# A change to a kernel

A Trainium2 kernel in raw Bass. Each change is traced through the code before it is run; then its result is given, and at the end why.

## The inputs

From the reference program:

~~~python
kernel_name = 'mk_vit_tower_d2_tok_img768_r4_d709d2'
~~~

The reference program's inputs, by name, type and shape:

~~~text
x: float32 [64, 3, 64, 64]
L0_tok_gamma: float32 [3840]
L0_tok_beta: float32 [3840]
L0_tok_W: float32 [3840, 192]
L0_tok_b: float32 [192]
L0_attn_qkv_w: float32 [576, 192]
L0_attn_qkv_b: float32 [576]
L0_attn_out_w: float32 [192, 192]
L0_attn_out_b: float32 [192]
L0_ffn_router_w: float32 [192, 8]
L0_ffn_router_b: float32 [8]
L0_ffn_w1: float32 [8, 192, 288]
L0_ffn_b1: float32 [8, 288]
L0_ffn_w2: float32 [8, 288, 192]
L0_ffn_b2: float32 [8, 192]
L1_attn_ln1_w: float32 [192]
L1_attn_ln1_b: float32 [192]
L1_attn_ln2_w: float32 [192]
L1_attn_ln2_b: float32 [192]
L1_attn_decay: float32 [192]
L1_attn_first: float32 [192]
L1_attn_Wk_a: float32 [192, 192]
L1_attn_Wv_a: float32 [192, 192]
L1_attn_Wr_a: float32 [192, 192]
L1_attn_Wo_a: float32 [192, 192]
L1_attn_Wk_f: float32 [768, 192]
L1_attn_Wv_f: float32 [192, 768]
L1_attn_Wr_f: float32 [192, 192]
L1_ffn_Wg: float32 [8, 192]
L1_ffn_bg: float32 [8]
L1_ffn_Wqkv: float32 [576, 192]
L1_ffn_bqkv: float32 [576]
L1_ffn_Wproj: float32 [192, 192]
L1_ffn_bproj: float32 [192]
L1_ffn_A: float32 [8, 16, 192]
L1_ffn_ba: float32 [8, 16]
L1_ffn_Bm: float32 [8, 576, 16]
L1_ffn_bb: float32 [8, 576]
~~~

## The kernel

This version passes the check below. Parts that the changes do not touch are left out, as marked.

~~~python
from contextlib import ExitStack
import numpy as np
import concourse.bass as bass
from concourse import mybir
F32 = mybir.dt.float32
F16 = mybir.dt.float16
ALU = mybir.AluOpType
ACT = mybir.ActivationFunctionType
AX = mybir.AxisListType.X
P = 128
C = 192
CB = C - P
SEQ = 16
NT = 8
TOK = NT * P
HALF = TOK // 2
# ... lines 17 to 20 left out
E = 8
HID = 288
NCH = E * HID // P
# ... lines 24 to 28 left out
WS = 16.0
# ... lines 30 to 32 left out
K_ID = 0
# ... lines 34 to 38 left out
K_N = K_TRI + E * E
C_QB0, C_B1, C_LN1WA, C_LN1WB, C_LN1BA, C_LN1BB, C_LN2WA, C_LN2WB, C_LN2BA, C_LN2BB, C_DECA, C_DECB, \
    C_FIRA, C_FIRB, C_BA, C_QB1 = 0, 5, 23, 24, 25, 26, 27, 28, 29, 30, 31, 32, 33, 34, 35, 36
C_N = 41
R_OUT, R_RT, R_PJ, R_GT, R_N = 0, C, C + E, 2 * C + E, 2 * C + 2 * E
LATE = {}
_at = 0
for _name, _width in (("kvr", 3 * C), ("wo", C), ("kf", KF), ("wr", C), ("gate", E), ("la", P),
                      ("qkv1", 3 * C), ("proj", C)):
    LATE[_name] = _at
    _at += _width
LATE_N = _at
EARLY = {"qkv0": 0, "out0": 3 * C, "router": 4 * C}
# ... lines 52 to 57 stand in the diff
        self.latest, self.count, self.total = {}, {}, 0
    def add(self, name, bank=None, by=None, at=None, counted=True):
        if bank is None:
            bank = self.total % 8
        self.bank[name] = bank
        self.before[name] = self.latest.get(bank)
        self.latest[bank] = name
        by = by or f"bank_free{bank}"
        self.count[by] = at or self.count.get(by, 0) + 1
        self.release[name] = (by, self.count[by])
        if counted:
            self.total += 1
            self.done[name] = self.total
def plan_fills():
    f = Fills()
    f.add("beta")
    for t in range(NT + 1):
        if t < NT:
            f.add(("tokT", t, 0))
            f.add(("tokT", t, 1), by="tokx_ready")
# ... lines 78 to 80 left out
        for pr in range(4):
# ... lines 82 to 85 left out
    def attention(a, hf):
        for s in SLOTS:
            f.add(("qkv", a, hf, s[0]), by="qkv_ready")
        for pr in range(2):
            f.add(("st", a, hf, pr), by="st_ready")
        for hl in range(2):
            for g in range(4):
                f.add(("va", a, hf, hl, g), by="v_dve_ready" if g % 2 == 0 else "v_act_ready")
            for g in range(2):
                f.add(("vb", a, hf, hl, g), by="v_act_ready")
            if hl == 0:
                for pr in range(2):
                    f.add(("s", a, hf, pr))
        for pr in range(2):
            f.add(("pt", a, hf, pr), by="pt_ready")
        for pr in range(2):
            f.add(("ot", a, hf, pr), by="ot_ready")
        for pr in range(2):
            f.add(("pj", a, hf, pr))
    norm("attn0")
    for hf in range(2):
# ... lines 107 to 121 stand in the diff
            f.add((n, part), by="kvr_ready")
    for pr in range(4):
        f.add(("wo", pr))
    norm("mix2")
    for hf in range(2):
        for m in range(6):
            f.add(("kf", hf, m), by="relu_ready")
        for pr in range(2):
            f.add(("r", hf, pr), by="tanh_ready")
# ... lines 131 to 133 left out
    for hf in range(2):
        f.add(("ce", hf))
        f.add(("la", hf), by="hw_ready", at=2 * hf + 1)
        attention(1, hf)
    return f
PHASES = ("attn0", "moe", "mix1", "mix2", "attn1")
def build(nc, tok_x, tok_w, tok_wh, tok_g, tok_bt, tok_b, early, moe1, moe2, moe_b2, late, full, cols, rows, consts,
          out):
    f = plan_fills()
    with ExitStack() as ctx:
        def sb(name, shape, dt=F32):
            return ctx.enter_context(nc.sbuf_tensor(name, shape, dt))
        def sem(name):
            return ctx.enter_context(nc.semaphore(name))
        H = sb("H", [P, NT, C])
        K = sb("K", [P, K_N])
        col = sb("col", [P, C_N])
# ... lines 151 to 166 left out
        gat = sb("gat", [P, 6, NT, E])
# ... lines 168 to 173 left out
        b2s = sb("b2s", [E, C])
# ... lines 175 to 178 left out
        R = sb("R", [P, 14 * RW])
        Q = sb("Q", [P, 6144])
        PS = ctx.enter_context(nc.psum_tensor("PS", [P, 8, 512], F32))
        def bank(name):
            return PS[:, f.bank[name], :]
# ... lines 184 to 203 left out
        raw_m2 = T[:, 0:NCH * C]
        m1a = R[:, 16384:16384 + M1].bitcast(F16).rearrange("p (l n) -> p l n", l=2)
        m1b = R[:, 16384 + M1:16384 + 2 * M1].bitcast(F16).rearrange("p (l n) -> p l n", l=2)
        m2 = sb("m2", [P, 2, NCH * C], F16)
        def qv(at, n):
            return Q[:, at:at + n].bitcast(F16)
        pairs = {"QA": qv(0, 512), "KA": qv(512, 512), "VA": qv(1024, 512), "KVB": qv(1536, 512), "QB": qv(2048, 512)}
        pairs = {k: v.rearrange("p (l n) -> p l n", l=2) for k, v in pairs.items()}
        ST = Q[:, 2560:3584].rearrange("p (r t k n) -> p r t k n", r=2, t=2, k=2)
        SM = Q[:, 3584:4352].rearrange("p (r h j) -> p r h j", r=2, j=SEQ)
        PT = Q[:, 4352:5376].bitcast(F16).rearrange("p (l t k n) -> p l t k n", l=2, t=4, k=2)
# ... lines 215 to 228 stand in the diff
        sy_bl = Q[:, 1280:1536].bitcast(F16)
        kfr = [Q[:, 1536 + 512 * i:2048 + 512 * i] for i in range(2)]
        kfs = [R[:, 512 * i:512 + 512 * i] for i in range(2)]
        kfh = Q[:, 3072:4608].bitcast(F16).rearrange("p (m n) -> p m n", m=6)
        kfl = Q[:, 4608:6144].bitcast(F16).rearrange("p (m n) -> p m n", m=6)
        tr_ = R[:, 2048:2048 + 768].rearrange("p (r n) -> p r n", r=2)
        uu = R[:, 3072:3072 + 768].rearrange("p (r n) -> p r n", r=2)
        xt_f = R[:, 4096:4096 + 2048].rearrange("p (r t k n) -> p r t k n", r=4, t=2, k=2)
        crep1 = R[:, 19456:20480].rearrange("p (t n) -> p t n", t=NT)
# ... lines 238 to 244 left out
        loaded = {n: sem("in_" + n) for n in ("consts", "cols", "tokw", "tokg", "early", "moe", "late", "full", "b2")}
        x_in = [sem(f"x_in{i}") for i in range(3)]
        out_done = sem("out_done")
        psum_filled = sem("psum_filled")
        bank_free = [sem(f"bank_free{i}") for i in range(8)]
        const_ready = sem("const_ready")
        cols_ready = sem("cols_ready")
        dve_step = sem("dve_step")
        act_step = sem("act_step")
# ... lines 254 to 258 left out
        hi_ready = sem("hi_ready")
# ... lines 260 to 264 left out
        wlo = sem("wlo")
        qkv_ready = sem("qkv_ready")
        bd_ready = sem("bd_ready")
        st_ready = sem("st_ready")
        v_act_ready = sem("v_act_ready")
        v_dve_ready = sem("v_dve_ready")
        smax_ready = sem("smax_ready")
        gmax_ready = sem("gmax_ready")
        exp_ready = sem("exp_ready")
        p_ready = sem("p_ready")
        pt_ready = sem("pt_ready")
        ot_ready = sem("ot_ready")
# ... lines 277 to 285 stand in the diff
        den_in = sem("den_in")
        den_ready = sem("den_ready")
        sy_ready = sem("sy_ready")
        xf_ready = sem("xf_ready")
        relu_ready = sem("relu_ready")
        sq_ready = sem("sq_ready")
        kf_ready = sem("kf_ready")
        tanh_ready = sem("tanh_ready")
        ce_ready = sem("ce_ready")
        hw_ready = sem("hw_ready")
# ... lines 296 to 302 stand in the diff
        moe_pieces = []
        for a in range(0, M1, 576):
            moe_pieces.append((raw_m1a[:, a:a + 576], m1a[:, 0, a:a + 576], m1a[:, 1, a:a + 576], WS))
        for a in range(0, M1, 576):
            moe_pieces.append((raw_m1b[:, a:a + 576], m1b[:, 0, a:a + 576], m1b[:, 1, a:a + 576], WS))
        for a in range(0, NCH * C, 576):
            moe_pieces.append((raw_m2[:, a:a + 576], m2[:, 0, a:a + 576], m2[:, 1, a:a + 576], WS))
        late_pieces = []
        raw_la = T[:, 0:LATE_N]
# ... lines 312 to 314 left out
        for a, b in late_cuts:
            late_pieces.append((raw_la[:, a:b], late_a[:, 0, a:b], late_a[:, 1, a:b], WS))
            late_pieces.append((raw_lb[:, a:b], late_b[:, 0, a:b], late_b[:, 1, a:b], WS))
        FW = 6 * C
        for a, b, s in ((0, 576, WS), (576, FW, WS), (FW, FW + 576, 1.0), (FW + 576, FULL_N, WS)):
            late_pieces.append((raw_f[:, a:b], fullp[:, 0, a:b], fullp[:, 1, a:b], s))
        NM, NL, N1 = len(moe_pieces), len(late_pieces), 2 * M1 // 576
        @block.sync
        def _(sp):
# ... lines 324 to 332 left out
            sp.dma_start(col[:], cols).then_inc(loaded["cols"], 16)
# ... lines 334 to 336 left out
            sp.dma_start(b2s[:], moe_b2).then_inc(loaded["b2"], 16)
# ... lines 338 to 341 left out
            sp.wait_ge(bank_free[f.bank["beta"]], 1)
            sp.dma_start(T[:, 0:2 * M1], moe1).then_inc(loaded["moe"], 16)
            sp.wait_ge(wlo, N1)
            sp.dma_start(raw_m2, moe2).then_inc(loaded["moe"], 16)
            sp.wait_ge(wlo, NM)
            sp.dma_start(T[:, 0:2 * LATE_N], late).then_inc(loaded["late"], 16)
            sp.wait_ge(wlo, NM + 2 * len(late_cuts))
            sp.dma_start(raw_f, full).then_inc(loaded["full"], 16)
            for pr in range(4):
                sp.wait_ge(h_ready, pr + 1)
                sp.dma_start(out[:, 2 * pr:2 * pr + 2, :], H[:, 2 * pr:2 * pr + 2, :]).then_inc(out_done, 16)
            sp.wait_ge(out_done, 4 * 16)
        @block.gpsimd
        def _(pool):
# ... lines 356 to 364 left out
            def low_part(n, raw, hi, lo):
                pool.wait_ge(whi, n + 1)
                nc.gpsimd.tensor_tensor(lo, raw, hi, ALU.subtract).then_inc(wlo, 1)
# ... lines 368 to 382 left out
            pool.wait_ge(wlo, NM + NL)
            nc.gpsimd.tensor_copy(fullp[64:64 + E, 0, FW + 576:FULL_N],
                                  fullp[64:64 + E, 1, FW + 576:FULL_N]).then_inc(wlo, 1)
            pool.wait_ge(wlo, NM + NL + 1)
# ... lines 387 to 404 left out
        def _(act):
            hn = [0]
            def filled(name):
                act.wait_ge(psum_filled, f.done[name])
            act.wait_ge(loaded["cols"], 48)
            nc.scalar.activation(col16[:], col[:], ACT.Copy, scale=WS).then_inc(cols_ready, 1)
            act.wait_ge(loaded["consts"], 16)
            nc.scalar.activation(id16[:], K[:, K_ID:K_ID + P], ACT.Copy).then_inc(cols_ready, 1)
            for a, b, s in ((R_OUT, C, WS * WS), (R_RT, E, WS), (R_PJ, C, WS * WS), (R_GT, E, WS)):
                nc.scalar.activation(rowh[:, a:a + b], rowr[:, a:a + b], ACT.Copy, scale=s).then_inc(cols_ready, 1)
            act.wait_ge(tokw_ready, 1)
            nc.scalar.activation(wt_hi[:], wf[:], ACT.Copy, scale=WS).then_inc(tokw_ready, 1)
            for t in range(NT):
                for i in range(2):
                    name = ("tokT", t, i)
                    filled(name)
                    if i == 0 and t >= 2:
                        act.wait_ge(psum_filled, f.done[("tok", t - 2)])
                    nc.scalar.activation(tx_hi[t % 2][:, 4 * i:4 * i + 4, :], bank(name), ACT.Copy).then_inc(hi_ready, 1)
                    hn[0] += 1
                if t == 0:
                    act.wait_ge(loaded["early"], 16)
                    nc.scalar.activation(early_a[:, 0, :], raw_early[:, 0], ACT.Copy, scale=WS).then_inc(wearly, 1)
                    nc.scalar.activation(early_b[:, 0, :], raw_early[:, 1], ACT.Copy, scale=WS).then_inc(wearly, 1)
            def high_part(raw, hi, lo, scale):
                nc.scalar.activation(hi, raw, ACT.Copy, scale=scale).then_inc(act_step, 1)
                ast[0] += 1
                nc.scalar.activation(raw, raw, ACT.Copy, scale=scale).then_inc(whi, 1)
            ast = [0]
            def x_high(phase):
                for pr in range(4):
                    name = ("x", phase, pr)
                    filled(name)
                    nc.scalar.activation(X_hi[:, 2 * pr:2 * pr + 2],
                                         bank(name).rearrange("p (t k n) -> p t k n", t=2, k=2),
                                         ACT.Copy).then_inc(hi_ready, 1)
                    hn[0] += 1
            def x_high_affine():
                for pr in range(4):
                    act.wait_ge(xf_ready, xf[0] + 1)
                    xf[0] += 1
                    nc.scalar.activation(X_hi[:, 2 * pr:2 * pr + 2], xt_f[:, pr], ACT.Copy).then_inc(hi_ready, 1)
# ... lines 447 to 449 left out
            def attention(a, hf):
                cb = C_QB0 if a == 0 else C_QB1
                for i, (s, o, m) in enumerate(SLOTS):
                    name = ("qkv", a, hf, s)
                    filled(name)
                    nc.scalar.activation(pairs[s][0:m, 0, :], bank(name)[0:m], ACT.Identity,
                                         bias=col16[0:m, cb + i:cb + i + 1]).then_inc(hi_ready, 1)
                    hn[0] += 1
                for pr in range(2):
# ... lines 459 to 461 left out
                    nc.scalar.activation(ST[:, pr, :, 0], v[:, :, 0], ACT.Copy).then_inc(act_step, 1)
                    nc.scalar.activation(ST[0:CB, pr, :, 1], v[0:CB, :, 1], ACT.Copy).then_inc(st_ready, 1)
                    ast[0] += 1
                for hl in range(2):
                    for g in range(4):
# ... lines 467 to 470 left out
                        nc.scalar.activation(VA[:, hl, 8 * g:8 * g + 8, :],
                                             bank(name).bitcast(F16).rearrange("p (s n) -> p s n", s=8),
                                             ACT.Copy).then_inc(v_act_ready, 1)
                        ev[0] += 1
                    for g in range(2):
                        name = ("vb", a, hf, hl, g)
                        filled(name)
                        nc.scalar.activation(VB[0:CB, hl, 16 * g:16 * g + 16, :],
                                             bank(name)[0:CB].bitcast(F16).rearrange("p (s n) -> p s n", s=16),
                                             ACT.Copy).then_inc(v_act_ready, 1)
# ... lines 481 to 485 left out
                for pr in range(2):
# ... lines 487 to 489 left out
                    nc.scalar.activation(PT[:, 0, 2 * pr:2 * pr + 2, 0], v[:, :, 0], ACT.Copy).then_inc(act_step, 1)
                    ast[0] += 1
                    nc.scalar.activation(PT[0:CB, 0, 2 * pr:2 * pr + 2, 1], v[0:CB, :, 1], ACT.Copy).then_inc(hi_ready, 1)
                    hn[0] += 1
                for pr in range(2):
# ... lines 495 to 497 left out
                    nc.scalar.activation(O_hi[:, 2 * pr:2 * pr + 2, 0], v[:, :, 0], ACT.Copy).then_inc(act_step, 1)
                    ast[0] += 1
                    nc.scalar.activation(O_hi[0:CB, 2 * pr:2 * pr + 2, 1], v[0:CB, :, 1], ACT.Copy).then_inc(hi_ready, 1)
                    hn[0] += 1
            x_high("attn0")
            act.wait_ge(loaded["moe"], 16)
# ... lines 504 to 506 left out
            act.wait_ge(loaded["moe"], 32)
# ... lines 508 to 510 left out
            x_high("moe")
            act.wait_ge(gmax_ready, 1)
            nc.scalar.activation(gat[:, 1], gat[:, 1], ACT.Exp).then_inc(exp_ready, 1)
            lp = [0]
            def late_high():
                if lp[0] < NL:
                    if lp[0] == 0:
                        act.wait_ge(loaded["late"], 16)
                    if lp[0] == 2 * len(late_cuts):
# ... lines 520 to 551 stand in the diff
            for i, n in enumerate("kvr"):
                dst, fn, sc = ((rK, ACT.Copy, 1 / WS), (rV, ACT.Copy, 1 / WS), (rT, ACT.Tanh, 0.5 / WS))[i]
                for part in range(3):
                    name = (n, part)
                    filled(name)
                    nc.scalar.activation(dst[:, 512 * part:512 * part + 512], bank(name), fn, scale=sc).then_inc(kvr_ready, 1)
            for i, (e1, e2) in enumerate(((E1f, E2f), (E1b, E2b))):
                act.wait_ge(rd_ready, i + 1)
                nc.scalar.activation(e2[:, 0:NR], e1[:, 0:NR], ACT.Relu).then_inc(act_step, 1)
                ast[0] += 1
                act.wait_ge(act_step, ast[0])
                nc.scalar.activation(e1[:, 0:NR], e1[:, 0:NR], ACT.Relu, scale=-1.0).then_inc(act_step, 1)
                nc.scalar.activation(e2[:, 0:NR], e2[:, 0:NR], ACT.Exp, scale=-1.0).then_inc(re_ready, 1)
                ast[0] += 1
                act.wait_ge(act_step, ast[0])
                nc.scalar.activation(e1[:, 0:NR], e1[:, 0:NR], ACT.Exp, scale=-1.0).then_inc(re_ready, 1)
            for i, e in enumerate((E1f, E1b, E2f)):
# ... lines 569 to 571 left out
            nc.scalar.activation(sy_ah, E1b[:, 0:TOK], ACT.Copy).then_inc(hi_ready, 1)
            nc.scalar.activation(sy_bh, E1b[:, TOK:NR], ACT.Copy).then_inc(hi_ready, 1)
            hn[0] += 2
            x_high_affine()
            for hf in range(2):
                for m in range(6):
# ... lines 578 to 582 left out
                    nc.scalar.activation(kfr[m % 2], bank(name), ACT.Relu, scale=1 / WS).then_inc(relu_ready, 1)
                    act.wait_ge(sq_ready, n + 1)
                    if hf and m == 0:
                        act.wait_ge(psum_filled, f.done[("kv", 0, 1)])
                    nc.scalar.activation(kfh[:, m], kfs[m % 2], ACT.Copy).then_inc(hi_ready, 1)
                    hn[0] += 1
                for pr in range(2):
                    name = ("r", hf, pr)
                    filled(name)
                    nc.scalar.activation(tr_[:, pr], bank(name)[:, 0:2 * C], ACT.Tanh, scale=0.5 / WS).then_inc(tanh_ready, 1)
            x_high("attn1")
            act.wait_ge(gmax_ready, 2)
            nc.scalar.activation(gat[:, 1], gat[:, 1], ACT.Exp).then_inc(exp_ready, 1)
            for hf in range(2):
# ... lines 597 to 599 left out
                nc.scalar.activation(ceF[:, sl], bank(name), ACT.Copy).then_inc(ce_ready, 1)
                nc.scalar.activation(cstack[0:E, sl], bank(name)[0:E], ACT.Copy).then_inc(act_step, 1)
                nc.scalar.activation(cstack[64:64 + E, sl], bank(name)[0:E], ACT.Copy).then_inc(hi_ready, 1)
                ast[0] += 1
                hn[0] += 1
                act.wait_ge(hw_ready, 2 * hf + 1)
                nc.scalar.activation(hw_hi[:, sl], hwF, ACT.Copy).then_inc(hi_ready, 1)
                hn[0] += 1
                attention(1, hf)
        @block.vector
        def _(dve):
            V = nc.vector
            chain = [0]
            hn = [0]
            nn = [0]
            ev = [0]
            def link(ins):
                ins.then_inc(dve_step, 1)
                chain[0] += 1
# ... lines 619 to 624 stand in the diff
            dve.wait_ge(loaded["consts"], 16)
            wgt = K[:, K_BNW:K_BNW + 30]
            def tok_stats(t):
                dve.wait_ge(x_in[t % 3], 16 * (t // 3 + 1))
                a = 0
                for i, (n, _) in enumerate(GROUPS):
                    ins = V.bn_stats(stats[:, t % 2, 6 * i:6 * i + 6], tok_in[t % 3][:, a:a + n])
                    a += n
                link(ins)
                link(V.tensor_tensor(wstats[:, t % 2], stats[:, t % 2], wgt, ALU.mult))
                V.bn_aggr(mv[:, t], wstats[:, t % 2]).then_inc(var_ready, 1)
            def tok_norm(t):
                dve.wait_ge(rstd_ready, t + 1)
                if t >= 2:
                    dve.wait_ge(psum_filled, f.done[("tokT", t - 2, 1)])
                dst = tx_n[t % 2]
                V.tensor_scalar(dst[:, 0:FEAT], tok_in[t % 3], mv[:, t, 0:1], rstd[:, t:t + 1],
                                ALU.subtract, ALU.mult).then_inc(dve_step, 1)
                chain[0] += 1
                V.tensor_scalar(dst[:, FEAT:1024], tok_in[t % 3][:, FEAT - 64:FEAT], mv[:, t, 0:1], rstd[:, t:t + 1],
                                ALU.subtract, ALU.mult).then_inc(tokn_ready, 1)
            def tok_low(t):
                for i in range(2):
# ... lines 648 to 650 left out
                    if i == 0:
                        V.tensor_tensor(tx_lo[t % 2][:, 0:4, :], b, tx_hi[t % 2][:, 0:4, :],
                                        ALU.subtract).then_inc(bank_free[f.bank[name]], 1)
                    else:
                        V.tensor_tensor(tx_lo[t % 2][:, 4:7, :], b[:, 0:3], tx_hi[t % 2][:, 4:7, :], ALU.subtract)
                        V.tensor_tensor(tx_hi[t % 2][64:P, 7, :], b[64:P, 3], tx_hi[t % 2][64:P, 7, :],
                                        ALU.subtract).then_inc(tokx_ready, 1)
            def tok_out(t):
                name = ("tok", t)
                filled(name)
                V.scalar_tensor_tensor(H[:, t], bank(name)[:, 0:C], 1.0 / WS, tokb[:], ALU.mult,
                                       ALU.add).then_inc(bank_free[f.bank[name]], 1)
                dve.wait_ge(bank_free[f.bank[name]], f.release[name][1])
# ... lines 664 to 685 left out
            V.scalar_tensor_tensor(wt_lo[:], wf[:], WS, wt_hi[:], ALU.mult, ALU.subtract).then_inc(tokw_ready, 1)
            dve.wait_ge(cols_ready, 6)
            for a, b, s in ((R_OUT, C, WS * WS), (R_RT, E, WS), (R_PJ, C, WS * WS), (R_GT, E, WS)):
                V.scalar_tensor_tensor(rowl[:, a:a + b], rowr[:, a:a + b], s, rowh[:, a:a + b], ALU.mult,
                                       ALU.subtract).then_inc(cols_ready, 1)
            filled("beta")
            V.tensor_tensor(tokb[:], tokb[:], bank("beta")[:, 0:C], ALU.add).then_inc(bank_free[f.bank["beta"]], 1)
            dve.wait_ge(bank_free[f.bank["beta"]], 1)
            dve.wait_ge(wearly, 2)
            V.scalar_tensor_tensor(early_a[:, 1], raw_early[:, 0], WS, early_a[:, 0], ALU.mult,
                                   ALU.subtract).then_inc(wearly, 1)
            V.scalar_tensor_tensor(early_b[0:CB, 1], raw_early[0:CB, 1], WS, early_b[0:CB, 0], ALU.mult,
                                   ALU.subtract).then_inc(wearly, 1)
# ... lines 699 to 704 left out
            def ln_norm(t, src, n, k):
                dve.wait_ge(rstd_ready, n)
                if k >= 4:
                    dve.wait_ge(psum_filled, x_fill(k - 4))
# ... lines 709 to 728 left out
            def x_low(phase):
                for pr in range(4):
# ... lines 731 to 735 left out
                    V.tensor_tensor(X_hi[64:P, 2 * pr:2 * pr + 2, 1], b[64:P, :, 1], X_hi[64:P, 2 * pr:2 * pr + 2, 1],
                                    ALU.subtract).then_inc(x_ready, 1)
            def x_affine(phase, wa, wb, ba, bb):
# ... lines 739 to 748 left out
                for pr in range(4):
# ... lines 750 to 753 left out
                    V.tensor_tensor(X_hi[64:P, 2 * pr:2 * pr + 2, 1], xt_f[64:P, pr, :, 1],
                                    X_hi[64:P, 2 * pr:2 * pr + 2, 1], ALU.subtract).then_inc(x_ready, 1)
            xfc = [0]
            def attention(a, hf, after_pair):
                cb = C_QB0 if a == 0 else C_QB1
                n0 = 2 * a + hf
                def low(i):
# ... lines 761 to 763 left out
                    V.scalar_tensor_tensor(pairs[s][0:m, 1, :], bank(name)[0:m], col16[0:m, cb + i:cb + i + 1],
                                           pairs[s][0:m, 0, :], ALU.add, ALU.subtract).then_inc(qkv_ready, 1)
                def spread(dst, src, nh, mask, i):
                    dve.wait_ge(qkv_ready, 5 * n0 + i + 1)
                    for l in range(2):
                        v = dst[:, l].rearrange("p s (h j) -> p s h j", h=nh)
                        w = src[:, l].rearrange("p (s j) -> p s j", j=SEQ)
                        for h in range(nh):
                            ins = V.tensor_scalar(v[:, :, h], w, K[:, mask + h:mask + h + 1], None, ALU.mult)
                    ins.then_inc(bd_ready, 1)
# ... lines 774 to 781 left out
                def softmax_in(pr):
# ... lines 783 to 790 left out
                    else:
                        V.tensor_scalar(SM[:, pr], s, sc, None, ALU.mult).then_inc(bank_free[f.bank[name]], 1)
                    dve.wait_ge(bank_free[f.bank[name]], f.release[name][1])
                    link(V.tensor_reduce(smx[:, pr, 0], SM[:, pr], AX, ALU.max))
                    V.tensor_tensor(SM[:, pr], SM[:, pr], smx[:, pr, 0][:, :, None].broadcast_to([P, 2 * NH, SEQ]),
                                    ALU.subtract).then_inc(smax_ready, 1)
# ... lines 797 to 816 left out
                for pr in range(2):
# ... lines 818 to 822 left out
                    V.tensor_tensor(PT[0:CB, 1, sl, 1], v[0:CB, :, 1], PT[0:CB, 0, sl, 1],
                                    ALU.subtract).then_inc(pt_ready, 1)
                for pr in range(2):
# ... lines 826 to 830 left out
                    V.tensor_tensor(O_hi[64:P, sl, 1], v[0:CB, :, 1], O_hi[0:CB, sl, 1],
                                    ALU.subtract).then_inc(ot_ready, 1)
                for pr in range(2):
# ... lines 834 to 836 left out
                    V.scalar_tensor_tensor(H[:, t:t + 2], bank(name)[:, 0:2 * C].rearrange("p (t n) -> p t n", t=2),
                                           1.0 / (WS * WS), H[:, t:t + 2], ALU.mult,
                                           ALU.add).then_inc(bank_free[f.bank[name]], 1)
                    dve.wait_ge(bank_free[f.bank[name]], f.release[name][1])
                    after_pair(2 * hf + pr)
            en = [0]
            def gates(which, twice):
# ... lines 844 to 846 left out
                V.tensor_scalar(gat[:, 0], lg, 1.0 / WS, None, ALU.mult).then_inc(bank_free[f.bank[name]], 1)
                dve.wait_ge(bank_free[f.bank[name]], f.release[name][1])
                link(V.tensor_reduce(gsum[:, 0], gat[:, 0], AX, ALU.max))
                V.tensor_tensor(gat[:, 1], gat[:, 0], gsum[:, 0][:, :, None].broadcast_to([P, NT, E]),
                                ALU.subtract).then_inc(gmax_ready, 1)
# ... lines 852 to 865 left out
                link(V.scalar_tensor_tensor(gat[:, 4], gat[:, 3], 1.5, gat[:, 2], ALU.is_lt, ALU.mult))
                if twice:
                    link(V.tensor_scalar(gat[:, 5], gat[:, 4], 2.0, None, ALU.mult))
# ... lines 869 to 875 left out
                if t + 1 < NT:
                    tok_low(t + 1)
                tok_out(t)
            norm_tiles(H)
            x_low("attn0")
            attention(0, 0, lambda pr: None)
            attention(0, 1, lambda pr: None)
            norm_tiles(H)
            x_low("moe")
# ... lines 885 to 910 stand in the diff
                link(V.tensor_scalar(Z[:, t], H[:, t], mv[:, t, 0:1], rstd[:, t:t + 1], ALU.subtract, ALU.mult))
                n = ln_stats(t, Z)
                ln_norm(t, Z, n, xc[0])
                xc[0] += 1
            x_affine("mix1", C_LN1WA, C_LN1WB, C_LN1BA, C_LN1BB)
            link(V.tensor_scalar(col[:, C_DECA:C_FIRB + 1], col[:, C_DECA:C_FIRB + 1], 1.0 / SEQ, None, ALU.mult))
            link(V.memset(rW0[:, 0:NR], 0.0))
            link(V.tensor_scalar(rW0[:, 0:TOK], rW0[:, 0:TOK], col[:, C_DECA:C_DECA + 1], None, ALU.add))
            link(V.tensor_scalar(rW0[:, TOK:NR], rW0[:, TOK:NR], col[:, C_DECB:C_DECB + 1], None, ALU.add))
# ... lines 920 to 922 left out
            def scan(dst, d0, d1, back, op0, op1, d0_flip=True):
                for a, b, _, _ in parts:
                    if back:
                        x = d0[:, a:b][:, ::-1] if d0_flip else d0[:, a:b]
                        ins = V.tensor_tensor_scan(dst[:, a:b][:, ::-1], x, d1[:, a:b][:, ::-1], 0.0, op0, op1)
                    else:
                        ins = V.tensor_tensor_scan(dst[:, a + 1:b + 1], d0[:, a:b], d1[:, a:b], 0.0, op0, op1)
# ... lines 930 to 932 left out
            for i, (M, D) in enumerate(((Mf, E1f), (Mb, E1b))):
# ... lines 934 to 936 left out
                for a, b, w, _ in parts:
                    ins = V.scalar_tensor_tensor(D[:, a:b], m[:, a:b], col[:, w:w + 1], rK[:, a:b], ALU.add,
# ... lines 939 to 941 left out
                ins.then_inc(rd_ready, 1)
# ... lines 943 to 954 left out
            V.tensor_tensor(E1f[:, 0:NR], mf, E2b[:, 0:NR], ALU.subtract).then_inc(rd_ready, 1)
            V.tensor_tensor(E1b[:, 0:NR], mb, E2b[:, 0:NR], ALU.subtract).then_inc(rd_ready, 1)
            for a, b, _, u in parts:
                ins = V.scalar_tensor_tensor(E2f[:, a:b], rK[:, a:b], col[:, u:u + 1], E2b[:, a:b], ALU.add,
# ... lines 959 to 961 left out
            ins.then_inc(rd_ready, 1)
# ... lines 963 to 974 left out
            V.tensor_tensor(sy_al, E1b[:, 0:TOK], sy_ah, ALU.subtract).then_inc(sy_ready, 1)
            next_high()
            V.tensor_tensor(sy_bl, E1b[:, TOK:NR], sy_bh, ALU.subtract).then_inc(sy_ready, 1)
            def wo_out(t):
                if t % 2 == 0:
                    name = ("wo", t // 2)
                    filled(name)
                    V.scalar_tensor_tensor(Z[:, t:t + 2], bank(name)[:, 0:2 * C].rearrange("p (t n) -> p t n", t=2),
                                           0.5 / WS, Z[:, t:t + 2], ALU.mult, ALU.add).then_inc(
                                               bank_free[f.bank[name]], 1)
                    dve.wait_ge(bank_free[f.bank[name]], f.release[name][1])
            norm_tiles(Z, wo_out)
            x_affine("mix2", C_LN2WA, C_LN2WB, C_LN2BA, C_LN2BB)
            for hf in range(2):
                for m in range(6):
# ... lines 990 to 995 left out
                    V.tensor_tensor(kfl[:, m], kfs[m % 2], kfh[:, m], ALU.subtract).then_inc(kf_ready, 1)
                for pr in range(2):
# ... lines 998 to 1001 left out
                    V.scalar_tensor_tensor(uu[:, pr], tr_[:, pr], 1.0, bank(name)[:, 0:2 * C], ALU.add,
                                           ALU.mult).then_inc(bank_free[f.bank[name]], 1)
                    dve.wait_ge(bank_free[f.bank[name]], f.release[name][1])
# ... lines 1005 to 1010 left out
            V.tensor_copy(crep1.rearrange("p t (r e) -> p t r e", e=E),
                          gat[:, 5][:, :, None, :].broadcast_to([P, NT, 16, E])).then_inc(gate_ready, 1)
            link(V.memset(cstack[0:96, :], 0.0))
            dve.sem_inc(gate_ready, 1)
            for hf in range(2):
# ... lines 1016 to 1018 left out
                V.tensor_tensor(cstack[32:32 + E, sl], bank(name)[0:E], cstack[0:E, sl],
                                ALU.subtract).then_inc(bank_free[f.bank[name]], 1)
# ... lines 1021 to 1026 left out
                V.tensor_tensor(hw_lo[:, sl], hwF, hw_hi[:, sl], ALU.subtract).then_inc(hw_ready, 1)
                attention(1, hf, lambda pr: dve.sem_inc(h_ready, 1))
        @block.tensor
        def _(pe):
            T_ = nc.tensor
            def free(name):
                if f.before[name]:
                    by, count = f.release[f.before[name]]
                    pe.wait_ge(readers[by], count)
            def mm(o, w, x, start, stop):
                return T_.matmul(o, w, x, start=start, stop=stop, skip_group_check=True)
            ident = K[:, K_ID:K_ID + P]
# ... lines 1039 to 1041 left out
            def beta():
# ... lines 1043 to 1050 left out
                last.then_inc(psum_filled, 1)
            beta()
            def tok_turn(t):
                pe.wait_ge(tokn_ready, t + 1)
                for i in range(2):
# ... lines 1056 to 1060 left out
                    last.then_inc(psum_filled, 1)
            def tok_product(t):
# ... lines 1063 to 1074 left out
                mm(o, hi[0:64, 7], wt_lo[0:64, 7], False, True).then_inc(psum_filled, 1)
# ... lines 1076 to 1082 left out
            def turn(phase):
                for pr in range(4):
# ... lines 1085 to 1093 left out
                    last.then_inc(psum_filled, 1)
            def by_rows(o, wa, wb, col0, m, hf, more=()):
                xa, xb = X_hi[:, 4 * hf:4 * hf + 4, 0], X_hi[:, 4 * hf:4 * hf + 4, 1]
                xl = X_lo[:, 4 * hf:4 * hf + 4]
                s = slice(col0, col0 + m)
                mm(o, wa[:, 0, s], xa, True, False)
                mm(o, wa[:, 0, s], xl, False, False)
                mm(o, wa[:, 1, s], xa, False, False)
                mm(o, wb[:, 0, s], xb, False, False)
                for w, x in more:
                    mm(o, w, x, False, False)
                return mm(o, wb[0:64, 1, s], xb[0:64], False, True)
# ... lines 1106 to 1115 left out
            def attention(a, hf):
# ... lines 1117 to 1119 left out
                for i, (s, o, m) in enumerate(SLOTS):
# ... lines 1121 to 1128 left out
                    by_rows(bank(name)[0:m], wa, wb, c0 + o, m, hf, more).then_inc(psum_filled, 1)
# ... lines 1130 to 1132 left out
                for pr in range(2):
# ... lines 1134 to 1146 left out
                    last.then_inc(psum_filled, 1)
                pe.wait_ge(bd_ready, 3 * n0 + 3)
                for hl in range(2):
                    for g in range(4):
# ... lines 1151 to 1155 left out
                        last.then_inc(psum_filled, 1)
                    for g in range(2):
# ... lines 1158 to 1162 left out
                        last.then_inc(psum_filled, 1)
                    if hl == 0:
                        for pr in range(2):
# ... lines 1166 to 1172 left out
                            last.then_inc(psum_filled, 1)
                for pr in range(2):
# ... lines 1175 to 1182 left out
                    last.then_inc(psum_filled, 1)
# ... lines 1184 to 1187 left out
                for pr in range(2):
# ... lines 1189 to 1202 left out
                    last.then_inc(psum_filled, 1)
                c1 = EARLY["out0"] if a == 0 else LATE["proj"]
                for pr in range(2):
                    name = ("pj", a, hf, pr)
                    free(name)
                    pe.wait_ge(ot_ready, 2 * n0 + pr + 1)
                    for j in range(2):
                        t = 2 * pr + j
                        last = by_tokens(bank(name)[:, C * j:C * j + C], O_hi[:, t, 0], O_lo[:, t], O_hi[:, t, 1],
                                         wa, wb, slice(c1, c1 + C), R_OUT if a == 0 else R_PJ)
                    last.then_inc(psum_filled, 1)
            turn("attn0")
            pe.wait_ge(wearly, 4)
            pe.wait_ge(cols_ready, 10)
            for hf in range(2):
                pe.wait_ge(x_ready, 2 * hf + 2)
                attention(0, hf)
            turn("moe")
            pe.wait_ge(x_ready, 8)
            free("router0")
            for t in range(NT):
# ... lines 1224 to 1272 stand in the diff
            for i in range(3):
                n = "kvr"[i]
                c0 = LATE["kvr"] + C * i
                for hf in range(2):
                    free((n, hf))
                    by_rows(bank((n, hf)), late_a, late_b, c0, P, hf).then_inc(psum_filled, 1)
                free((n, 2))
                for hf in range(2):
                    last = by_rows(bank((n, 2))[64 * hf:64 * hf + 64], late_a, late_b, c0 + P, CB, hf)
                last.then_inc(psum_filled, 1)
            pe.wait_ge(sy_ready, 3)
            c0 = slice(LATE["wo"], LATE["wo"] + C)
            for pr in range(4):
                name = ("wo", pr)
                free(name)
                for j in range(2):
                    t = 2 * pr + j
                    o = bank(name)[:, C * j:C * j + C]
                    x = slice(P * t, P * t + P)
# ... lines 1292 to 1299 left out
                last.then_inc(psum_filled, 1)
            turn("mix2")
            for hf in range(2):
                pe.wait_ge(x_ready, 12 + 2 * hf + 2)
                for m in range(6):
                    name = ("kf", hf, m)
                    free(name)
                    by_rows(bank(name), late_a, late_b, LATE["kf"] + P * m, P, hf).then_inc(psum_filled, 1)
                for pr in range(2):
# ... lines 1309 to 1314 left out
                    last.then_inc(psum_filled, 1)
# ... lines 1316 to 1327 left out
                    last.then_inc(psum_filled, 1)
# ... lines 1329 to 1334 left out
            last.then_inc(psum_filled, 1)
            pe.wait_ge(gate_ready, 3)
            for hf in range(2):
# ... lines 1338 to 1341 left out
                last.then_inc(psum_filled, 1)
                name = ("la", hf)
                free(name)
                by_rows(bank(name), late_a, late_b, LATE["la"], P, hf).then_inc(psum_filled, 1)
# ... lines 1346 to 1376 left out
def kernel(**inputs):
# ... lines 1378 to 1438 left out
    for name, a in (("tok_x", tok_x), ("tok_w", tok_w), ("tok_wh", tok_wh), ("tok_g", tok_g), ("tok_bt", tok_bt),
# ... lines 1440 to 1444 left out
        args.append(nc.dram_tensor(name, a.shape, F32, kind="ExternalInput").ap())
    args.append(nc.dram_tensor("out", (P, NT, C), F32, kind="ExternalOutput").ap())
# ... lines 1447 to 1449 left out
~~~

## The check

Each version is built for the chip and then run in the instruction-level simulator with its race detector on. The run must end, and the outputs must be finite and agree with the reference within bounds. A version can fail by a data race, a semaphore race, a deadlock, NaN or inf, wrong values, a read of memory that it has not written, or a refusal by the build. The simulator fills memory that was never written with NaN and refuses most reads of bytes that still belong to an earlier tile. The race detector takes semaphore waits and drains, with what follows from them, as order. Queue order serves between TensorE's matmuls and transposes, except in the row-tile case below; on another engine it does not order a compute instruction's write after an earlier compute instruction's read, whatever the distance. It also counts as data races, when nothing orders them, two engines on one PSUM bank and 32-partition quadrant, reads included; two matmuls from different row tiles of one tiling mode into one bank and quadrant; and two Pool instructions in which different Q7 cores both read or both write the same 16 partitions, the cores being counted from each operand's start partition. A wait on an engine's compute instruction covers its earlier compute instructions. Most reads of SBUF or PSUM bytes last written under another tensor's name are refused, padding included.

## Change 1, to the kernel above

~~~diff
--- before.py
+++ after.py
@@ -52,6 +52,17 @@
 EARLY_N = 4 * C + E
 FULL_N = 6 * C + 3 * C + 3 * C
 SLOTS = (("QA", 0, P), ("KA", P, P), ("VA", 2 * P, P), ("KVB", 3 * P, P), ("QB", 4 * P, CB))
+UNITS = 2 * E
+def unit_chunks(u):
+    e = u % E
+    n = 2 * u + u // 4
+    chunks = []
+    if e % 4 == 0:
+        chunks.append((n, 2 * E + e // 4, 4 + u // 4 % 2))
+        n += 1
+    else:
+        n += 1
+    return chunks + [(n + i, 2 * e + i, (2 * u + i) % 4) for i in range(2)]
 class Fills:
     def __init__(self):
         self.bank, self.before, self.done, self.release = {}, {}, {}, {}
@@ -107,15 +118,17 @@
         attention(0, hf)
     norm("moe")
     f.add("router0")
+    for u in range(UNITS + 1):
+        if u < UNITS:
+            for n, _, _ in unit_chunks(u):
+                f.add(("h", n), bank=n % 4, by="gelu_ready")
+        if u:
+            for pr in range(2):
+                f.add(("y", u - 1, pr), bank=4 + 2 * ((u - 1) % 2) + pr)
     for hf in range(2):
-        f.add(("ct", hf), bank=hf, by="ct_ready")
-        for i in range(4):
-            f.add(("moe", hf, i), bank=4 + i, counted=False)
-        for c in range(NCH):
-            if c % 2 == 0 or c >= 16:
-                f.add(("g", hf, c), bank=2 + (c // 2 if c < 16 else c - 8) % 2, by="hg_ready",
-                      at=NCH * hf + c + (2 if c < 16 else 1))
-            f.add(("h", hf, c), bank=c % 2, by="gelu_ready")
+        f.add(("ct", hf), by="ct_ready")
+    for pr in range(4):
+        f.add(("b2", pr))
     norm("mix1")
     for n in "kvr":
         for part in range(3):
@@ -215,14 +228,12 @@
         O_hi = Q[:, 5376:5888].bitcast(F16).rearrange("p (t k n) -> p t k n", t=4, k=2)
         O_lo = Q[:, 5888:6144].bitcast(F16).rearrange("p (t n) -> p t n", t=4)
         smx = sb("smx", [P, 2, 3, 2 * NH])
-        rk = Q[:, 1024:1536].rearrange("p (t e f) -> p t e f", t=NT, e=E)
-        rk2 = Q[:, 1536:2048].rearrange("p (t e f) -> p t e f", t=NT, e=E)
-        ge = [Q[:, 512 * i:512 * i + 512] for i in range(2)]
-        hg = [Q[:, 1024 + 512 * i:1536 + 512 * i] for i in range(2)]
-        hgh = [Q[:, 2048 + 256 * i:2304 + 256 * i].bitcast(F16) for i in range(2)]
-        hgl = [Q[:, 2560 + 256 * i:2816 + 256 * i].bitcast(F16) for i in range(2)]
-        crep = Q[:, 3072:3072 + NT * E * 32].rearrange("p (t n) -> p t n", t=NT)
-        ctT = Q[0:E, 5120:6144]
+        rk = Q[:, 5120:5632].rearrange("p (t e f) -> p t e f", t=NT, e=E)
+        rk2 = Q[:, 5632:6144].rearrange("p (t e f) -> p t e f", t=NT, e=E)
+        ge = [Q[:, 512 * i:512 * i + 512] for i in range(3)]
+        hgh = [Q[:, 1536 + 512 * i:1792 + 512 * i].bitcast(F16) for i in range(6)]
+        hgl = [Q[:, 1792 + 512 * i:2048 + 512 * i].bitcast(F16) for i in range(6)]
+        ctT = Q[0:E, 4608:5632]
         sy_ah = Q[:, 0:512].bitcast(F16)
         sy_al = Q[:, 512:1024].bitcast(F16)
         sy_bh = Q[:, 1024:1280].bitcast(F16)
@@ -277,9 +288,7 @@
         gate_ready = sem("gate_ready")
         ct_ready = sem("ct_ready")
         gelu_ready = sem("gelu_ready")
-        hg_ready = sem("hg_ready")
-        hgp_ready = sem("hgp_ready")
-        moe_done = sem("moe_done")
+        hp_ready = sem("hp_ready")
         kvr_ready = sem("kvr_ready")
         rd_ready = sem("rd_ready")
         re_ready = sem("re_ready")
@@ -296,7 +305,7 @@
         h_ready = sem("h_ready")
         readers = {"tokx_ready": tokx_ready, "x_ready": x_ready, "xf_ready": xf_ready, "qkv_ready": qkv_ready,
                    "st_ready": st_ready, "v_dve_ready": v_dve_ready, "v_act_ready": v_act_ready, "pt_ready": pt_ready,
-                   "ot_ready": ot_ready, "ct_ready": ct_ready, "hg_ready": hg_ready, "gelu_ready": gelu_ready,
+                   "ot_ready": ot_ready, "ct_ready": ct_ready, "gelu_ready": gelu_ready,
                    "kvr_ready": kvr_ready, "relu_ready": relu_ready, "tanh_ready": tanh_ready, "hw_ready": hw_ready}
         readers.update({f"bank_free{i}": bank_free[i] for i in range(8)})
         block = ctx.enter_context(nc.Block())
@@ -520,32 +529,26 @@
                         act.wait_ge(loaded["full"], 16)
                     high_part(*late_pieces[lp[0]])
                     lp[0] += 1
+            for u in range(UNITS):
+                for n, c, slot in unit_chunks(u):
+                    filled(("h", n))
+                    if n >= 3:
+                        act.wait_ge(hp_ready, n - 2)
+                    b = col[:, C_B1 + c:C_B1 + c + 1]
+                    nc.scalar.activation(ge[n % 3], bank(("h", n)), ACT.Gelu, bias=b,
+                                         scale=1.0 / WS).then_inc(act_step, 1)
+                    ast[0] += 1
+                    if u >= 2:
+                        filled(("y", u - 2, 1))
+                    nc.scalar.activation(hgh[slot], bank(("h", n)), ACT.Gelu, bias=b,
+                                         scale=1.0 / WS).then_inc(gelu_ready, 1)
+                if u > 1:
+                    late_high()
+                    late_high()
             for hf in range(2):
                 name = ("ct", hf)
                 filled(name)
                 nc.scalar.activation(ctT[:, HALF * hf:HALF * (hf + 1)], bank(name)[0:E], ACT.Copy).then_inc(ct_ready, 1)
-                def gelu(c):
-                    name = ("h", hf, c)
-                    n = NCH * hf + c
-                    filled(name)
-                    if n >= 2:
-                        act.wait_ge(hg_ready, n - 1)
-                    nc.scalar.activation(ge[c % 2], bank(name), ACT.Gelu, bias=col[:, C_B1 + c:C_B1 + c + 1],
-                                         scale=1.0 / WS).then_inc(gelu_ready, 1)
-                def hidden_high(c):
-                    n = NCH * hf + c
-                    act.wait_ge(hg_ready, n + 1)
-                    if n >= 2:
-                        act.wait_ge(moe_done, n - 1)
-                    nc.scalar.activation(hgh[c % 2], hg[c % 2], ACT.Copy).then_inc(hi_ready, 1)
-                    hn[0] += 1
-                gelu(0)
-                for c in range(NCH):
-                    if c + 1 < NCH:
-                        gelu(c + 1)
-                    hidden_high(c)
-                    if hf or c > 2:
-                        late_high()
             while lp[0] < NL:
                 late_high()
             x_high_affine()
@@ -619,6 +622,8 @@
                 dve.wait_ge(dve_step, chain[0])
             def filled(name):
                 dve.wait_ge(psum_filled, f.done[name])
+            def released(name):
+                dve.wait_ge(bank_free[f.bank[name]], f.release[name][1])
             def next_high():
                 hn[0] += 1
                 dve.wait_ge(hi_ready, hn[0])
@@ -885,26 +890,33 @@
             dve.wait_ge(loaded["b2"], 16)
             link(V.tensor_scalar(b2s[:], b2s[:], WS, None, ALU.mult))
             gates(0, False)
-            V.tensor_copy(crep.rearrange("p t (e r) -> p t e r", e=E),
-                          gat[:, 4][:, :, :, None].broadcast_to([P, NT, E, 32])).then_inc(gate_ready, 1)
-            for hf in range(2):
-                for c in range(NCH):
-                    n = NCH * hf + c
-                    g = c if c >= 16 else c - c % 2
-                    filled(("g", hf, g))
-                    dve.wait_ge(gelu_ready, n + 1)
-                    if n >= 2:
-                        dve.wait_ge(hgp_ready, n - 1)
-                    V.tensor_tensor(hg[c % 2], ge[c % 2], bank(("g", hf, g)), ALU.mult).then_inc(hg_ready, 1)
-                    next_high()
-                    V.tensor_tensor(hgl[c % 2], hg[c % 2], hgh[c % 2], ALU.subtract).then_inc(hgp_ready, 1)
-                for i in range(4):
-                    name = ("moe", hf, i)
-                    dve.wait_ge(moe_done, NCH * (hf + 1))
-                    t = 4 * hf + i
-                    V.scalar_tensor_tensor(H[:, t], bank(name)[:, 0:C], 1.0 / WS, H[:, t], ALU.mult,
-                                           ALU.add).then_inc(bank_free[f.bank[name]], 1)
-                    dve.wait_ge(bank_free[f.bank[name]], f.release[name][1])
+            V.tensor_scalar(gat[:, 5], gat[:, 4], 1.0 / WS, None, ALU.mult).then_inc(gate_ready, 1)
+            dve.wait_ge(gate_ready, 1)
+            for u in range(UNITS + 1):
+                if u < UNITS:
+                    for n, _, slot in unit_chunks(u):
+                        dve.wait_ge(gelu_ready, n + 1)
+                        V.tensor_tensor(hgl[slot], ge[n % 3], hgh[slot], ALU.subtract).then_inc(hp_ready, 1)
+                if u:
+                    hf, e = divmod(u - 1, E)
+                    for pr in range(2):
+                        name = ("y", u - 1, pr)
+                        filled(name)
+                        if e:
+                            released(("y", u - 2, pr))
+                        for j in range(2):
+                            t = 4 * hf + 2 * pr + j
+                            ins = V.scalar_tensor_tensor(H[:, t], bank(name)[:, C * j:C * j + C], gat[:, 5, t, e:e + 1],
+                                                         H[:, t], ALU.mult, ALU.add)
+                        ins.then_inc(bank_free[f.bank[name]], 1)
+            for pr in range(4):
+                name = ("b2", pr)
+                filled(name)
+                released(("y", E * (pr // 2) + E - 1, pr % 2))
+                V.scalar_tensor_tensor(H[:, 2 * pr:2 * pr + 2], bank(name)[:, 0:2 * C].rearrange("p (t n) -> p t n", t=2),
+                                       1.0 / WS, H[:, 2 * pr:2 * pr + 2], ALU.mult,
+                                       ALU.add).then_inc(bank_free[f.bank[name]], 1)
+                dve.wait_ge(bank_free[f.bank[name]], f.release[name][1])
             for t in range(NT):
                 n = ln_stats(t, H)
                 dve.wait_ge(rstd_ready, n)
@@ -1224,49 +1236,44 @@
                 last = by_tokens(bank("router0")[:, E * t:E * t + E], X_hi[:, t, 0], X_lo[:, t], X_hi[:, t, 1],
                                  early_a, early_b, slice(EARLY["router"], EARLY_N), R_RT)
             last.then_inc(psum_filled, 1)
+            pe.wait_ge(wlo, NM)
+            for u in range(UNITS + 1):
+                if u < UNITS:
+                    for n, c, _ in unit_chunks(u):
+                        free(("h", n))
+                        by_rows(bank(("h", n)), m1a, m1b, P * c, P, u // E).then_inc(psum_filled, 1)
+                if u:
+                    v = u - 1
+                    q = v // 4
+                    r = slice(32 * (v % 4), 32 * (v % 4) + 32)
+                    terms = [(r, 4 + q % 2, 2 * E + q % 2)] + [(slice(0, P), s_, c) for n, c, s_ in unit_chunks(v)[-2:]]
+                    pe.wait_ge(hp_ready, unit_chunks(v)[-1][0] + 1)
+                    for pr in range(2):
+                        free(("y", v, pr))
+                        for j in range(2):
+                            o = bank(("y", v, pr))[:, C * j:C * j + C]
+                            x = slice(P * (2 * pr + j), P * (2 * pr + j) + P)
+                            for i, (rows_, slot, c) in enumerate(terms):
+                                w = slice(C * c, C * c + C)
+                                mm(o, hgh[slot][rows_, x], m2[rows_, 0, w], i == 0, False)
+                                mm(o, hgl[slot][rows_, x], m2[rows_, 0, w], False, False)
+                                last = mm(o, hgh[slot][rows_, x], m2[rows_, 1, w], False, i == 2)
+                        last.then_inc(psum_filled, 1)
             pe.wait_ge(gate_ready, 1)
-            pe.wait_ge(wlo, NM)
             for hf in range(2):
                 name = ("ct", hf)
                 free(name)
                 for i in range(4):
                     last = T_.transpose(bank(name)[0:E, P * i:P * i + P], gat[:, 4, 4 * hf + i], ident)
                 last.then_inc(psum_filled, 1)
-                pe.wait_ge(ct_ready, hf + 1)
-                for i in range(4):
-                    name = ("moe", hf, i)
-                    free(name)
-                    mm(bank(name)[:, 0:C], ctT[:, HALF * hf + P * i:HALF * hf + P * i + P], b2s[:], True, False)
-                def hidden(c):
-                    if c % 2 == 0 or c >= 16:
-                        name = ("g", hf, c)
-                        free(name)
-                        for i in range(4):
-                            t = 4 * hf + i
-                            if c < 16:
-                                g = gat[:, 4, t, c // 2:c // 2 + 1].broadcast_to([P, P])
-                            else:
-                                g = crep[:, t, P * (c - 16):P * (c - 15)]
-                            last = T_.transpose(bank(name)[:, P * i:P * i + P], g, ident)
-                        last.then_inc(psum_filled, 1)
-                    name = ("h", hf, c)
-                    free(name)
-                    by_rows(bank(name), m1a, m1b, P * c, P, hf).then_inc(psum_filled, 1)
-                def down(c):
-                    pe.wait_ge(hgp_ready, NCH * hf + c + 1)
-                    w = slice(C * c, C * c + C)
-                    for i in range(4):
-                        o = bank(("moe", hf, i))[:, 0:C]
-                        x = slice(P * i, P * i + P)
-                        mm(o, hgh[c % 2][:, x], m2[:, 0, w], False, False)
-                        mm(o, hgl[c % 2][:, x], m2[:, 0, w], False, False)
-                        last = mm(o, hgh[c % 2][:, x], m2[:, 1, w], False, c == NCH - 1)
-                    last.then_inc(moe_done, 1)
-                hidden(0)
-                for c in range(NCH):
-                    if c + 1 < NCH:
-                        hidden(c + 1)
-                    down(c)
+            pe.wait_ge(ct_ready, 2)
+            for pr in range(4):
+                name = ("b2", pr)
+                free(name)
+                for j in range(2):
+                    t = 2 * pr + j
+                    last = mm(bank(name)[:, C * j:C * j + C], ctT[:, P * t:P * t + P], b2s[:], True, True)
+                last.then_inc(psum_filled, 1)
             turn("mix1")
             pe.wait_ge(x_ready, 12)
             pe.wait_ge(wlo, NM + NL + 1)
~~~

### Trace

1. Hunks in order.
- `unit_chunks(u)` numbers hidden chunks: n, weight chunk c, slot.
- `plan_fills` uses `("h", n)` in banks 0-3, `("y", v, pr)` in banks 4-7, then `ct` and `b2` in default banks.
- Views of Q: rk and rk2 at 5120:6144, three `ge`, six `hgh`/`hgl`, `ctT` at 4608:5632.
- Semaphores: `hg_ready`, `hgp_ready` and `moe_done` go, `hp_ready` comes.
- ACT: two Gelu reads per chunk, `late_high` twice per unit from u=2, `ct` copies afterwards.
- DVE: `released`, gate scale into `gat[:, 5]`, `hgl`, gated sums into H, `b2` sums.
- PE: h, y, ct, b2 in the new order.

2. Is n dense? u=0 gives (0,16,4),(1,0,0),(2,1,1). u=1: n=2, then 3, so 3,4 in slots 2,3. u=3: 7,8. u=4: n=8+1=9, so 9 (c=17, slot 5),10,11. u=5: 12,13. u=8: n=16+2=18 (c=16, slot 4),19,20. u=15: 33+1, so 34,35. There are 36 chunks, all in order, so `hp_ready` and `gelu_ready` counts of n+1 agree with n.

3. Do `done` numbers follow PE order? The plan adds the chunks of u, then y of u-1, both pr; then ct 0,1; then b2 0..3. PE runs the same loops and increments `psum_filled` once per name. The uncounted `moe` name is gone. Agreement is complete.

4. Can the pipeline stall? PE: h0,h1,h2 (banks 0,1,2); h3 (bank 3), h4 (bank 0, needs gelu_ready 1); then y0 waits `hp_ready` 3. ACT at n=3 waits `hp_ready` 1, which DVE gives after gelu_ready 1. DVE does n=0..4, then waits for y0. PE then does h5, h6, y1 (`hp_ready` 5). ACT at u=2 waits for y0, which precedes h5 on PE anyway. y2 takes banks 4,5 and needs the release of y0, which DVE gives at u=1. The last trip, u=16, has only y15, waiting for `hp_ready` 36. No cycle appears.

5. Does `late_high` block ACT? `loaded["late"]` follows `sp.wait_ge(wlo, NM)`, fed by Pool from `whi` increments that stand before the Gelu loop. Pieces left over run in `while lp[0] < NL`. Pool's loop is among the omitted lines; nothing printed there depends on the loop removed.

6. Are `ge` buffers overwritten early? ACT n writes `ge[n % 3]` after `hp_ready` n-2, meaning chunk n-3 was subtracted by DVE. DVE reads after gelu_ready n+1, on the second Gelu, whose completion covers the first. Ordered both ways.

7. Are `hgh`/`hgl` slots overwritten while PE reads? Pair slots (2u+i)%4 were last used by unit u-2; `filled(("y", u - 2, 1))` precedes the write. Slot 4+q%2, written at u=4q, was last read by unit 4q-5, earlier than u-2. DVE writes `hgl` only after gelu_ready n+1, hence after that wait.

8. Two Gelu reads of one bank: `bank(("h", n))` is released by the second only, and PE's `free(("h", n+4))` waits on that count. DVE never reads banks 0-3 in this loop, and ACT never banks 4-7. No bank conflict.

9. Row tiles: the first term reads 32 partitions at 32*(v%4), up to start 96, K=32, from `hgh[slot]` and `m2`, which start alike. The Trainium skill's TensorE page allows row positions 0/32/64/96. Within one y bank all K=32 matmuls share one row tile; the others have K=128, another tiling mode. The bank's next K=32 matmul from another row tile is y of v+2, after `free`, which waits on DVE's read. So no unordered pair of row tiles in one mode meets in a bank.

10. Accumulation: j=0 ends its nine matmuls before j=1 starts with `i == 0`. By the skill's PSUM page, `first_mm` clears bits, not data, so the finished j=0 columns stay. `b2` has two single matmuls with start and stop in one bank, equally safe.

11. Values: m2 carries WS and `gat[:, 5]` is gate/WS, so the sum is gate·y. Remainder rows: c=16+q%2 with rows 32*(e%4), the order the old `crep` implied. b2s is scaled by WS and divided out. Gating after the product is linear, so the result is the same.

12. H updates: y v reads what y v-1 wrote to the same tiles; `if e: released(("y", u - 2, pr))` orders that. At e=0 of hf=1 tiles 4..7 are fresh. `b2` pr=0..3 waits y7 pr 0, y7 pr 1, y15 pr 0, y15 pr 1: tiles 0-1, 2-3, 4-5, 6-7 as required. Each b2 then waits for its own release before `ln_stats`. The `[P,1]` scalar from `gat[:, 5]` needs a wait or an explicit drain for the race detector; `dve.wait_ge(gate_ready, 1)` gives the wait.

13. Could a `bank_free` wait be met by a different increment? All increments in this section come from DVE. y9's in bank 6 follows PE's `free` on y7's, so counts come in plan order.

14. Q overlaps: `hgh[5]` ends at 4608, `hgl[5]` within it. `ctT` overlaps rk, but PE waits `gate_ready` 1 before the transposes and ACT writes after the fill, so the DVE uses of rk are over. The old attention views were consumed before `turn("moe")`. `gates(1, True)` now puts rk over `kfl`; its router fill comes after PE's kf products, so those reads are over too. Views in omitted lines 238-244 are not visible. `ctT` is written fully by ACT before `pe.wait_ge(ct_ready, 2)`.

15. Counters: 36 `hi_ready` increments go from ACT and 36 `next_high` calls go from DVE. `gate_ready` keeps one increment here, so the later wait for 3 holds. `gat[:, 4]` for ct was written before `gate_ready` 1; `gat[:, 5]` was unused with `twice` false, and its later rewrite follows the b2 waits.

16. Weighing: no printed line yields a fault. The riskiest new access is ACT's rewrite of an `hgh` slot while PE multiplies from it, closed by `filled(("y", u - 2, 1))`. The remaining doubt is the builder's acceptance of operands starting at partition 96, which the skill allows. The forecast is a pass.

Verdict before the run: it passes the check (chance of passing: 77 in 100).

### Result

The version passed the check.

## Why change 1 passed

A near version failed with a data race:

~~~text
RaceCondition: Single-core race (core 0)
WRITE(Q) without proper synchronization with prior op READ(Q) which is DVE instruction #377, but this WRITE is only synchronized with DVE instructions through #370.
Prior Instruction I-1659 : DVE TensorTensor wait:S[dve_step]>=107 out=[dt.float32@Q_set+1024:[[6144, 128], [1, 512]]] in=[dt.float32@Q_set+1024:[[6144, 128], [1, 512]], dt.float32@Q_set+1536:[[6144, 128], [1, 512]]] op=AluOpType.add  update:S[dve_step]++1
[cut]
~~~

From that version to this one:

~~~diff
--- before.py
+++ after.py
@@ -229,6 +229,6 @@
         O_lo = Q[:, 5888:6144].bitcast(F16).rearrange("p (t n) -> p t n", t=4)
         smx = sb("smx", [P, 2, 3, 2 * NH])
-        rk = Q[:, 1024:1536].rearrange("p (t e f) -> p t e f", t=NT, e=E)
-        rk2 = Q[:, 1536:2048].rearrange("p (t e f) -> p t e f", t=NT, e=E)
+        rk = Q[:, 5120:5632].rearrange("p (t e f) -> p t e f", t=NT, e=E)
+        rk2 = Q[:, 5632:6144].rearrange("p (t e f) -> p t e f", t=NT, e=E)
         ge = [Q[:, 512 * i:512 * i + 512] for i in range(3)]
         hgh = [Q[:, 1536 + 512 * i:1792 + 512 * i].bitcast(F16) for i in range(6)]
~~~

The easiest place to break is the overlap in time between `gates(0, False)` and the first Gelus. The kernel before the change put `pe.wait_ge(gate_ready, 1)` ahead of `hidden(0)`, so no Gelu could start until DVE had left the gates. The change moves that wait behind the whole unit loop: the first `h` fills need `pe.wait_ge(wlo, NM)` and their banks. ACT's printed waits in this stretch are `gmax_ready` 1 and `filled(("h", n))`; `hp_ready` starts at n=3. ACT may therefore write `ge` and `hgh` while DVE still computes gates.

What keeps this right is the placement: `rk` and `rk2` at 5120:6144, clear of `ge`, `hgh` and `hgl`, which fill 0:4608. `ctT` (4608:5632) does cross `rk`, but ACT writes it only after the transposes behind `gate_ready`.

The near version had them at 1024:1536 and 1536:2048, exactly `ge[2]` and then `hgh[0]` with `hgl[0]`. Its message names a DVE add reading Q+1024 and Q+1536, #377, with the write ordered only through #370. The writing instruction is not named; likely it is ACT's Gelu into `hgh[0]` (n=1) or `ge[2]` (n=2). The deciding rule, from the check and the message: a write needs a wait covering an earlier read on another engine.

On a chip. No chip run of this version is shown, and a pass in the simulator leaves that open.

The trace in hindsight. The forecast was right, but the central risk was met only in part. Step 14 tested `rk` against `ctT` and closed that with `gate_ready`; it never asked whether the early Gelus run beside the gates, and only its Q ranges keep them apart. Step 14 is false in "`hgh[5]` ends at 4608, `hgl[5]` within it": `hgh[5]` is 4096:4352 and `hgl[5]` is 4352:4608. The other counts hold: 36 chunks, nine matmuls, slots and banks. Step 5 leaned on Pool's left-out loop, and step 14 on a `gates(1, True)` call that is not printed. The pass settles step 16's doubt about operands at partition 96 for the build and simulator.

To carry over. When a change moves a wait such as `gate_ready` behind work that it used to hold back, list the scratch views still in use before that wait and compare their ranges with every buffer the released work writes.
